# Triangle attention followed by a windowed Hilbert-order selective scan

A Trainium2 kernel in Tile, and a series of changes to it. Each change is traced through the code, then its result is given.

The kernel normalises the image, runs row attention with a triangle bias into `x1_d`, then runs a selective scan over bands of windows and writes the sum of its result and `x1_d` to `out`. In the attention loop each step `s` works on several rows at different stages: TensorE writes scores, transposes and projections to PSUM, VectorE and ScalarE evacuate them, and GpSimd builds the bias tiles. The attention pools hold eight PSUM banks in all, and the tiles of tag `m` take turns in one bank. In the scan phase each unit runs one `tensor_tensor_scan`, while `script` entries run at fixed places and the `Filler` places further work between units according to `credit`. Semaphores derived from the tile accesses order the engines, and a slot is handed on only when all accesses to its earlier tile are done.

## The inputs

The reference program's inputs, by name, type and shape:

~~~text
x: float32 [1, 256, 256, 128]
L0_conv_mask: float32 [1, 256, 256]
L0_conv_ln_w: float32 [128]
L0_conv_ln_b: float32 [128]
L0_conv_w_tri: float32 [128, 4]
L0_conv_w_q: float32 [128, 128]
L0_conv_w_k: float32 [128, 128]
L0_conv_w_v: float32 [128, 128]
L0_conv_w_g: float32 [128, 128]
L0_conv_b_g: float32 [128]
L0_conv_w_o: float32 [128, 128]
L0_conv_b_o: float32 [128]
L1_conv_in_proj_w: float32 [512, 128]
L1_conv_conv_w: float32 [256, 1, 3, 3]
L1_conv_conv_b: float32 [256]
L1_conv_x_proj_w: float32 [4, 40, 256]
L1_conv_dt_projs_w: float32 [4, 256, 8]
L1_conv_dt_projs_b: float32 [4, 256]
L1_conv_A_logs: float32 [1024, 16]
L1_conv_Ds: float32 [1024]
L1_conv_ln_w: float32 [256]
L1_conv_ln_b: float32 [256]
L1_conv_out_proj_w: float32 [128, 256]
~~~

## The kernel

This version passes the check below. Parts that the changes do not touch are left out, as marked.

~~~python
import itertools
import math
from contextlib import ExitStack
import numpy as np
import concourse.bass as bass
import concourse.tile as tile
from concourse import mybir
from concourse.masks import make_identity
from concourse._compat import with_exitstack
F32 = mybir.dt.float32
AF = mybir.ActivationFunctionType
ALU = mybir.AluOpType
AX = mybir.AxisListType
PSUM = bass.MemoryType.PSUM
DRAM = bass.MemoryType.DRAM
P = 128
IMG = 256
NT = IMG * IMG
C = 128
NH = 4
HC = 32
DI = 256
NS = 16
DTR = 8
KD = 4
WIN = 8
BW = 64
NSEQ = BW // WIN
SEQ = 2 * WIN * WIN
GS = 4
GT = GS * SEQ
NQ = 4
NBLK = 4
FLOOR = -40.0
CEIL = 40.0
EPS = 1e-5
INF = 1e9
def hilbert_positions():
    def xy2d(n, x, y):
        d = 0
        s = n // 2
        while s > 0:
            rx = 1 if (x & s) > 0 else 0
            ry = 1 if (y & s) > 0 else 0
            d += s * s * ((3 * rx) ^ ry)
            if ry == 0:
# ... lines 47 to 84 left out
):
    nc = tc.nc
    dram = ctx.enter_context(tc.tile_pool(name="dram", bufs=1, space=DRAM))
    xn_d = dram.tile([C, NT], F32, name="xn_d")
    tri_d = dram.tile([NH, IMG, IMG], F32, name="tri_d")
    x1_d = dram.tile([C, NT], F32, name="x1_d")
    nc.scalar.preload_act_table_set("natural_log_exp_and_others")
    const = ctx.enter_context(tc.tile_pool(name="const", bufs=1))
    ident = const.tile([P, P], F32, name="ident")
    make_identity(nc, ident)
    gmat = const.tile([P, P], F32, name="gmat")
    nc.sync.dma_start(out=gmat, in_=group_mean)
    eps = const.tile([P, 1], F32, name="eps")
    nc.vector.memset(eps, EPS)
    one = const.tile([P, 1], F32, name="one")
    nc.vector.memset(one, 1.0)
    stats = const.tile([P, NT // 512, 6], F32, name="stats")
    gn = const.tile([P, 2, 2], F32, name="gn")
    def column(pool, name, src, n=1):
        t = pool.tile([P, n], F32, name=name)
        nc.sync.dma_start(out=t, in_=src)
        return t
    def rsqrt(dst, var):
        nc.scalar.activation(dst, var, AF.Ln, bias=eps)
        nc.scalar.activation(dst, dst, AF.Exp, scale=-0.5)
    def logistic(e):
        nc.scalar.activation(e, e, AF.Exp, scale=-1.0)
        nc.scalar.activation(e, e, AF.Ln, bias=one)
        nc.scalar.activation(e, e, AF.Exp, scale=-1.0)
    def group_norm(which):
        with tc.tile_pool(name=f"gn{which}", bufs=1) as sp, tc.tile_pool(
            name=f"gnp{which}", bufs=1, space=PSUM
        ) as pp:
            mv = sp.tile([P, 2], F32, name="mv")
            nc.vector.bn_aggr(mv, stats.rearrange("p n s -> p (n s)"))
            mg_p = pp.tile([P, 1], F32, name="mg_p")
            nc.tensor.matmul(mg_p, gmat, mv[:, 0:1], start=True, stop=True)
            mg = sp.tile([P, 1], F32, name="mg")
            nc.vector.tensor_copy(mg, mg_p)
            dm = sp.tile([P, 1], F32, name="dm")
            nc.vector.tensor_sub(dm, mv[:, 0:1], mg)
            vv = sp.tile([P, 1], F32, name="vv")
            nc.vector.scalar_tensor_tensor(vv, dm, dm, mv[:, 1:2], ALU.mult, ALU.add)
            vg_p = pp.tile([P, 1], F32, name="vg_p")
# ... lines 129 to 134 left out
    wts = ctx.enter_context(tc.tile_pool(name="wts", bufs=1))
    def late_column(name, src, n):
        t = wts.tile([P, n], F32, name=name)
        nc.scalar.dma_start(out=t, in_=src)
        return t
    win = wts.tile([P, 2 * DI], F32, name="win")
    nc.scalar.dma_start(out=win, in_=in_proj)
    wtap = wts.tile([P, 2, 9], F32, name="wtap")
# ... lines 143 to 146 left out
    wx = wts.tile([P, 2, 2, P], F32, name="wx")
# ... lines 148 to 160 left out
    wdt = wts.tile([P, 2, DI], F32, name="wdt")
# ... lines 162 to 173 left out
    units_at = wts.tile([P, 1], F32, name="units_at")
    nc.vector.tensor_add(units_at, ident[:, DTR : DTR + 1], ident[:, 32 + DTR : 33 + DTR])
    wout = wts.tile([P, 2, C], F32, name="wout")
# ... lines 177 to 183 left out
    dsk = wts.tile([P, 2, KD], F32, name="dsk")
    nc.scalar.dma_start(out=dsk, in_=d_skip)
    dsum = wts.tile([P, 2], F32, name="dsum")
    nc.vector.tensor_reduce(dsum, dsk, AX.X, ALU.add)
    perm = wts.tile([P, 2, P], F32, name="perm")
    permt = wts.tile([P, 2, P], F32, name="permt")
# ... lines 190 to 195 left out
    with tc.tile_pool(name="pmp", bufs=1, space=PSUM) as pp:
        pt_p = pp.tile([P, 2, P], F32, name="pt_p")
# ... lines 198 to 200 left out
        ca_p = pp.tile([P, P], F32, name="ca_p")
        nc.tensor.matmul(ca_p, perm[:, 0], perm[:, 1], start=True, stop=True)
        carry = wts.tile([P, P], F32, name="carry")
        nc.vector.tensor_copy(carry, ca_p)
    zpool = ctx.enter_context(tc.tile_pool(name="zd", bufs=1, space=DRAM))
    bdiag = [
        [
            zpool.tile([NBLK, P, 64, 8], F32, name=f"z{k}{nh}")
# ... lines 209 to 212 left out
    with tc.tile_pool(name="st", bufs=3) as sp:
        CH = 4096
        for i in range(NT // CH):
            xt = sp.tile([P, CH], F32, name="xt")
# ... lines 217 to 222 left out
    with tc.tile_pool(name="lnc", bufs=1) as cp, tc.tile_pool(
        name="lnx", bufs=3
    ) as xp, tc.tile_pool(name="lnt", bufs=3) as tp, tc.tile_pool(
        name="lnp", bufs=2, space=PSUM
    ) as pp:
        avg = cp.tile([P, P], F32, name="avg")
# ... lines 229 to 231 left out
        wt = cp.tile([P, NH], F32, name="wt")
        nc.sync.dma_start(out=wt, in_=w_tri)
        zero = cp.tile([P, 512], F32, name="zero")
# ... lines 235 to 241 left out
        CH = 2048
        tri_rows = tri_d.rearrange("h m n -> h (m n)")
        for i in range(NT // CH):
            xt = xp.tile([P, CH], F32, name="xt")
            nc.sync.dma_start(out=xt, in_=x[:, i * CH : (i + 1) * CH])
            xn = xp.tile([P, CH], F32, name="xn")
            tri = tp.tile([NH, CH], F32, name="tri")
            for j in range(CH // 512):
                cols = slice(j * 512, (j + 1) * 512)
                xg = tp.tile([P, 512], F32, name="xg")
                nc.gpsimd.tensor_scalar(xg, xt[:, cols], ga, gb, ALU.mult, ALU.add)
                mean = pp.tile([P, 512], F32, name="mean")
                nc.tensor.matmul(mean, avg, xg, start=True, stop=True)
                xc = tp.tile([P, 512], F32, name="xc")
                nc.vector.tensor_sub(xc, xg, mean)
                sq = tp.tile([P, 512], F32, name="sq")
                nc.scalar.activation(sq, xc, AF.Square)
                var = pp.tile([P, 512], F32, name="var")
                nc.tensor.matmul(var, avg, sq, start=True, stop=True)
                rs = tp.tile([P, 512], F32, name="rs")
# ... lines 262 to 264 left out
                tr = pp.tile([NH, 512], F32, name="tr")
# ... lines 266 to 271 left out
    with tc.tile_pool(name="atc", bufs=1) as cp, tc.tile_pool(
        name="atx", bufs=7
    ) as xp, tc.tile_pool(name="att", bufs=3) as tp, tc.tile_pool(
        name="ats", bufs=8
    ) as wp, tc.tile_pool(name="atps", bufs=1, space=PSUM) as ps_s, tc.tile_pool(
        name="atpt", bufs=1, space=PSUM
    ) as ps_t, tc.tile_pool(name="atpm", bufs=1, space=PSUM) as ps_m, tc.tile_pool(
        name="atpo", bufs=1, space=PSUM
    ) as ps_o:
        wq = cp.tile([P, C], F32, name="wq")
        wk = cp.tile([P, C], F32, name="wk")
        wv = cp.tile([P, C], F32, name="wv")
        wg = cp.tile([P, C], F32, name="wg")
        wo = cp.tile([P, C], F32, name="wo")
# ... lines 286 to 289 left out
        trib = cp.tile([P, NH, 2, IMG], F32, name="trib")
# ... lines 291 to 295 left out
        def side0(name):
            return ps_m.tile([P, 512], F32, name=name, tag="m")
        class Pair:
            def __init__(self, pr):
                self.toks = slice(pr * 512, (pr + 1) * 512)
                self.pr = pr
            def load(self):
                self.xn = xp.tile([P, 512], F32, name="xn")
                nc.sync.dma_start(out=self.xn, in_=xn_d[:, self.toks])
                self.mb = xp.tile([P, 512], F32, name="mb")
                nc.sync.dma_start(
                    out=self.mb, in_=mask[:, self.toks].partition_broadcast(P)
                )
            def load_residual(self):
                self.xr = xp.tile([P, 512], F32, name="xr", bufs=5)
                nc.sync.dma_start(out=self.xr, in_=x[:, self.toks])
            def mask_bias(self):
                nc.gpsimd.tensor_scalar(self.mb, self.mb, -1.0, INF, ALU.add, ALU.mult)
            def queries(self):
                self.q_p = side0("q_p")
                nc.tensor.matmul(self.q_p, wq, self.xn, start=True, stop=True)
            def queries_out(self):
                self.qs = tp.tile([P, 512], F32, name="qs")
                nc.scalar.mul(self.qs, self.q_p, 1.0 / math.sqrt(HC))
            def keys(self):
                self.k_p = side0("k_p")
                nc.tensor.matmul(self.k_p, wk, self.xn, start=True, stop=True)
            def keys_out(self):
                self.ks = tp.tile([P, 512], F32, name="ks")
                nc.scalar.copy(self.ks, self.k_p)
            def values(self):
                self.v_p = side0("v_p")
                for j in range(4):
                    nc.tensor.matmul(
                        self.v_p[:, j * C : (j + 1) * C],
                        self.xn[:, j * P : (j + 1) * P],
                        wv,
                        start=True,
                        stop=True,
                    )
            def values_out(self):
                self.vs = tp.tile([P, 2, 2, C], F32, name="vs", bufs=4)
                nc.scalar.copy(self.vs.rearrange("p r n c -> p (r n c)"), self.v_p)
            def gates(self):
                self.g_p = side0("g_p")
                nc.tensor.matmul(self.g_p, wg, self.xn, start=True, stop=True)
            def gates_out(self):
                self.gate = tp.tile([P, 512], F32, name="gate")
                nc.vector.tensor_scalar(self.gate, self.g_p, bg, FLOOR, ALU.add, ALU.max)
            def shares(self):
                self.rd_p = side0("rd_p")
                for r in range(2):
                    wide = rows[2 * self.pr + r].wide
                    for mc in range(2):
                        at = r * IMG + mc * P
                        nc.tensor.transpose(
                            self.rd_p[:, at : at + P],
                            wide[:, mc].rearrange("p h c -> p (h c)"),
                            ident,
                        )
            def shares_out(self):
                nc.vector.tensor_mul(self.gate, self.gate, self.rd_p)
            def gather(self):
                self.og = tp.tile([P, 512], F32, name="og")
                nc.vector.tensor_mul(self.og, self.o_p, self.gate)
            def project(self):
                self.y_p = ps_o.tile([P, 512], F32, name="y_p", tag="o")
                nc.tensor.matmul(self.y_p, wo, self.og, start=True, stop=True)
            def project_out(self):
                nc.vector.scalar_tensor_tensor(
                    self.xr, self.y_p, bo, self.xr, ALU.add, ALU.add
                )
            def store(self):
                nc.vector.bn_stats(stats[:, self.pr, :], self.xr)
                nc.sync.dma_start(out=x1_d[:, self.toks], in_=self.xr)
        class Row:
            def __init__(self, pair, r):
                self.pair, self.r = pair, r
                self.row = slice(r * IMG, (r + 1) * IMG)
                self.at = [None, None]
                self.nmax = [None, None]
                self.aT_p = [None] * NH
                self.aT = [None] * NH
            def bias(self):
                self.tm = wp.tile([P, 2 * NH, IMG], F32, name="tm", bufs=3)
                nc.gpsimd.tensor_add(
                    self.tm,
                    trib.rearrange("p h m n -> p (h m) n"),
                    self.pair.mb[:, self.row].unsqueeze(1).to_broadcast([P, 2 * NH, IMG]),
                )
            def scores(self):
                self.sc = [
                    ps_s.tile([P, 2, 2, IMG], F32, name=f"sc{hp}") for hp in range(2)
                ]
                for mc in range(2):
                    m0 = self.r * IMG + mc * P
                    for h in range(NH):
                        nc.tensor.matmul(
                            self.sc[h // 2][:, h % 2, mc, :],
                            self.pair.qs[h * HC : (h + 1) * HC, m0 : m0 + P],
                            self.pair.ks[h * HC : (h + 1) * HC, self.row],
                            start=True,
                            stop=True,
                        )
            def add(self, hp):
                self.at[hp] = wp.tile([P, 4, IMG], F32, name="at")
                nc.vector.tensor_add(
                    self.at[hp],
                    self.sc[hp].rearrange("p h m n -> p (h m) n"),
                    self.tm[:, 4 * hp : 4 * hp + 4],
                )
            def peak(self, hp):
                self.nmax[hp] = wp.tile([P, 4], F32, name="nmax")
                nc.vector.tensor_reduce(
                    self.nmax[hp], self.at[hp], AX.X, ALU.max, negate=True
                )
            def exps(self, hp, js):
                if hp == 0 and js[0] == 0:
                    self.den = wp.tile([P, NH, 2], F32, name="den")
                for j in js:
                    nc.scalar.activation(
                        self.at[hp][:, j, :],
                        self.at[hp][:, j, :],
                        AF.Exp,
                        bias=self.nmax[hp][:, j : j + 1],
                        accum_out=self.den[:, 2 * hp + j // 2, j % 2 : j % 2 + 1],
                    )
            def invert(self):
                self.rden = wp.tile([P, NH, 2], F32, name="rden")
                nc.vector.reciprocal(self.rden, self.den)
            def widen(self):
                self.wide = wp.tile([P, 2, NH, HC], F32, name="wide", bufs=4)
                nc.gpsimd.tensor_copy(
                    self.wide,
                    self.rden.rearrange("p h m -> p m h")
                    .unsqueeze(3)
                    .to_broadcast([P, 2, NH, HC]),
                )
            def turn(self, hp):
                for hh in range(2):
                    h = 2 * hp + hh
                    aT_p = ps_t.tile([P, 2, IMG], F32, name=f"aT_p{hh}")
                    for n in range(2):
                        for mc in range(2):
                            nc.tensor.transpose(
                                aT_p[:, n, mc * P : (mc + 1) * P],
                                self.at[hp][:, 2 * hh + mc, n * P : (n + 1) * P],
                                ident,
                            )
                    self.aT_p[h] = aT_p
            def turn_out(self, hp):
                for hh in range(2):
                    h = 2 * hp + hh
                    self.aT[h] = tp.tile([P, 2, IMG], F32, name=f"aT{h}")
                    if hh == 0:
                        nc.vector.tensor_copy(self.aT[h], self.aT_p[h])
                    else:
                        nc.scalar.copy(self.aT[h], self.aT_p[h])
            def mix(self):
                pair = self.pair
                if self.r == 0:
                    pair.o_p = ps_o.tile([P, 512], F32, name="o_p", tag="o")
                for n in range(2):
                    for h in range(NH):
                        base = h * HC
                        nc.tensor.matmul(
                            pair.o_p[base : base + HC, self.row],
                            pair.vs[:, self.r, n, base : base + HC],
                            self.aT[h][:, n, :],
                            start=(n == 0),
                            stop=(n == 1),
                        )
        pairs = [Pair(pr) for pr in range(n_pairs)]
        rows = [Row(p, r) for p in pairs for r in range(2)]
        def pick(items, i):
            return items[i] if 0 <= i < len(items) else None
        with tc.manual_schedule():
            for pair in pairs[0:4]:
                pair.load()
            first = pairs[0]
            first.mask_bias()
            rows[0].bias()
            rows[1].bias()
            first.queries()
            first.queries_out()
            first.keys()
            first.keys_out()
            rows[0].scores()
            first.values()
            first.values_out()
            for s in range(n_rows + 4):
                sg, odd = divmod(s, 2)
                now, nxt, mid, old = (
                    pick(rows, s),
                    pick(rows, s + 1),
                    pick(rows, s - 2),
                    pick(rows, s - 3),
                )
                ahead, behind, done = (
                    pick(pairs, sg + 1),
                    pick(pairs, sg - 1),
                    pick(pairs, sg - 2),
                )
                if not odd:
                    if sg + 4 < n_pairs:
                        pairs[sg + 4].load()
                    if behind:
                        behind.load_residual()
                    if ahead:
                        ahead.mask_bias()
                if s + 2 < n_rows:
                    rows[s + 2].bias()
                if old:
                    old.mix()
                if now:
                    now.add(0)
                    now.peak(0)
                if mid:
                    mid.turn(0)
                if now:
                    now.exps(0, [0])
                if done and not odd:
                    done.gather()
                if mid:
                    mid.turn_out(0)
                if now:
                    now.exps(0, [1, 2, 3])
                if odd and behind:
                    behind.shares()
                if not odd and behind:
                    behind.gates()
                    behind.gates_out()
                if now:
                    now.add(1)
                if mid:
                    mid.turn(1)
                    mid.turn_out(1)
                if now:
                    now.peak(1)
                if odd and behind:
                    behind.shares_out()
                if not odd and ahead:
                    ahead.queries()
                    ahead.queries_out()
                if not odd and done:
                    done.project()
                    done.project_out()
                if now:
                    now.exps(1, [0, 1, 2, 3])
                if nxt:
                    nxt.scores()
                if odd and ahead:
                    ahead.values()
                    ahead.values_out()
                if not odd and ahead:
                    ahead.keys()
                    ahead.keys_out()
                if odd and done:
                    done.store()
                if not odd and behind:
                    logistic(behind.gate)
                if 0 <= s - 1 < n_rows:
                    rows[s - 1].invert()
                    rows[s - 1].widen()
    ga, gb = group_norm(1)
    one_p = ctx.enter_context(tc.tile_pool(name="one", bufs=1))
    two_p = ctx.enter_context(tc.tile_pool(name="two", bufs=2))
    thr_p = ctx.enter_context(tc.tile_pool(name="thr", bufs=3))
    for_p = ctx.enter_context(tc.tile_pool(name="for", bufs=4))
    cdr = ctx.enter_context(tc.tile_pool(name="cd", bufs=3, space=DRAM))
    ps_x = ctx.enter_context(tc.tile_pool(name="psx", bufs=2, space=PSUM))
    ps_y = ctx.enter_context(tc.tile_pool(name="psy", bufs=1, space=PSUM))
    ps_a = ctx.enter_context(tc.tile_pool(name="psa", bufs=1, space=PSUM))
    ps_b = ctx.enter_context(tc.tile_pool(name="psb", bufs=1, space=PSUM))
    x1_i = x1_d.rearrange("c (y x) -> c y x", x=IMG)
    out_i = out.rearrange("c (y x) -> c y x", x=IMG)
    da_tiles = [one_p.tile([P, GS, NQ, SEQ], F32, name=f"da{i}") for i in range(3)]
    da_edge = [None] * 3
    def side(name):
        return ps_a.tile([P, 512], F32, name=name, tag="a")
    def fill(name):
        return ps_b.tile([P, 512], F32, name=name, tag="b")
    class Band:
        def __init__(self, index):
            wr, cb_ = divmod(index, IMG // BW)
            self.x0 = cb_ * BW
            self.y0 = [hf * (IMG // 2) + wr * WIN for hf in range(2)]
            self.xct = [None, None]
            self.gated = None
            self.ysb = {}
        def load(self):
            x0 = self.x0
            self.xg = xg = two_p.tile([P, WIN + 2, 2, BW + 2], F32, name="xg")
# ... lines 589 to 606 left out
        def normalise(self):
            for t in self.inner:
                yield 0
                nc.scalar.activation(t, t, AF.Identity, bias=gb, scale=ga)
        def expand(self):
            flat = self.xg.rearrange("p y f x -> p (y f x)")
            n = flat.shape[-1] // 3
            self.xin = one_p.tile([P, 2, WIN + 2, 2, BW + 2], F32, name="xin")
# ... lines 615 to 630 left out
        def tap(self, g, dh, tap):
            dy, dx = divmod(tap, 3)
            x0 = g * GS * WIN + dx
            scaled = thr_p.tile([P, GS, SEQ], F32, name="tap")
# ... lines 635 to 646 left out
        def conv(self, g):
            self.xct[g] = two_p.tile([P, GS, DI], F32, name="xct")
            yield 0
            scaled = self.tap(g, 0, 0)
            for dh in range(2):
# ... lines 652 to 669 left out
                e = two_p.tile([P, 512], F32, name="e")
# ... lines 671 to 683 left out
        def finish(self, g):
            if self.gated is None:
                self.gated = one_p.tile([P, 2, NSEQ, SEQ], F32, name="gated")
            for s2 in range(GS // 2):
# ... lines 688 to 702 left out
                e = two_p.tile([P, 512], F32, name="e")
                nc.vector.tensor_scalar(e, z_p, FLOOR, None, ALU.max)
                st = two_p.tile([P, 2, 6], F32, name="st")
                mv = two_p.tile([P, 2, 2], F32, name="mv")
# ... lines 707 to 712 left out
                rs = two_p.tile([P, 2], F32, name="rs")
                rsqrt(rs, mv[:, :, 1])
                neg = two_p.tile([P, 2], F32, name="neg")
                nc.scalar.activation(neg, rs, AF.Copy, scale=-1.0)
                nb = two_p.tile([P, 2], F32, name="nb")
                for j in range(2):
                    nc.scalar.activation(
                        nb[:, j : j + 1],
                        mv[:, j, 0:1],
                        AF.Identity,
                        scale=neg[:, j : j + 1],
                    )
                yield 0
                nc.vector.tensor_mul(e, e, z_p)
                yn = one_p.tile([P, 2, DI], F32, name="yn")
                for j in range(2):
                    nc.scalar.activation(
# ... lines 730 to 732 left out
                        bias=nb[:, j : j + 1],
                        scale=rs[:, j : j + 1],
                    )
                yield 256
                w_p = fill("w_p")
                for dh in range(2):
                    for j in range(2):
# ... lines 740 to 743 left out
                        )
                yield 0
                for dh in range(2):
                    half = w_p[:, dh * DI : (dh + 1) * DI]
                    nc.scalar.activation(
# ... lines 749 to 751 left out
                        bias=lb1[:, dh : dh + 1],
                        scale=lw1[:, dh : dh + 1],
                    )
                yield 0
                nc.vector.tensor_mul(
                    self.gated[:, :, s : s + 2].rearrange("p d s l -> p d (s l)"),
                    w_p.rearrange("p (d l) -> p d l", d=2),
                    e.rearrange("p (d l) -> p d l", d=2),
                )
        def store(self):
            cols = slice(self.x0, self.x0 + BW)
            res = one_p.tile([P, 2, WIN, BW], F32, name="res")
            for hf, y0 in enumerate(self.y0):
                nc.sync.dma_start(out=res[:, hf], in_=x1_i[:, y0 : y0 + WIN, cols])
            for hf, y0 in enumerate(self.y0):
                for dh in range(2):
                    yield 512
                    if dh == 0:
                        o_p = fill("o_p1")
                    nc.tensor.matmul(
                        o_p,
                        wout[:, dh, :],
                        self.gated[:, dh].rearrange(
                            "p s (y f x) -> p f y s x", f=2, y=WIN
                        )[:, hf],
                        start=(dh == 0),
                        stop=(dh == 1),
                    )
                rf = res[:, hf].rearrange("p y x -> p (y x)")
                yield 0
                nc.vector.tensor_add(rf, rf, o_p)
                nc.sync.dma_start(out=out_i[:, y0 : y0 + WIN, cols], in_=res[:, hf])
    def token_blocks(t):
        return t.rearrange("c (h s t) -> c h s t", h=2, s=GS)
    def token_order(t):
        return t.rearrange("c (s h t) -> c h s t", h=2, s=GS)
    class Job:
        def __init__(self, band, g, o):
            self.band, self.g, self.o = band, g, o
            self.dt = [[None] * 2, [None] * 2]
            self.du = [[None] * 2, [None] * 2]
            self.dut = [None, None]
            self.diag = {}
            self.cc = {}
        def u_mm(self, dh):
            self.u_p = side("u_p")
            u_v = token_blocks(self.u_p)
            for s in range(GS):
                nc.tensor.matmul(
                    u_v[:, :, s],
                    self.band.xct[self.g][:, s, dh * P : (dh + 1) * P],
                    perm[:, self.o],
                    start=True,
                    stop=True,
                    is_transpose=True,
                )
        def u_ev(self, dh):
            if dh == 0:
                self.u = one_p.tile([P, 2, GT], F32, name="u")
            nc.scalar.copy(self.u[:, dh], self.u_p)
            if self.o == 0:
                if dh == 0:
                    self.skip = one_p.tile([P, 2, GS, SEQ], F32, name="skip")
# ... lines 815 to 820 left out
        def xd_mm(self, dh):
            if dh == 0:
                self.xd_p = side("xd_p")
            nc.tensor.matmul(
                self.xd_p,
                wx[:, dh, self.o],
                self.u[:, dh],
                start=(dh == 0),
                stop=(dh == 1),
            )
        def xd_ev(self):
            self.xd = one_p.tile([P, GT], F32, name="xd")
            nc.scalar.activation(self.xd, self.xd_p, AF.Identity, bias=units_at)
        def bt_mm(self):
            self.c_d = cdr.tile([2 * NS, GT], F32, name="c_d")
# ... lines 836 to 847 left out
        def bt_ev(self):
            self.bt = two_p.tile([P, NBLK, 2, NS], F32, name="bt")
            nc.scalar.copy(
                self.bt.rearrange("p b k n -> p (b k n)"), self.bt_p[:, 0 : NBLK * 32]
            )
# ... lines 853 to 868 left out
        def diag_load(self, back, nh):
            t = two_p.tile([P, NBLK, 64, 8], F32, name="diag")
            nc.sync.dma_start(
                out=t, in_=bdiag[self.o + 2 * back][nh].rearrange("b p t n -> p b t n")
            )
            self.diag[back, nh] = t
        def cc_load(self, back, q):
            t = thr_p.tile([P, NQ, GS, SEQ], F32, name="cc")
            r = back * NS + q * NQ
            nc.sync.dma_start(
                out=t.rearrange("p n s t -> p n (s t)"),
                in_=self.c_d[r : r + NQ].partition_broadcast(P),
            )
            self.cc[back, q] = t
        def dt_mm(self, back, dh):
            self.dt_p = side("dt_p")
            rows = slice(32 * back, 32 * back + DTR + 1)
            nc.tensor.matmul(
                token_order(self.dt_p),
                wdt[rows, self.o, dh * P : (dh + 1) * P],
                token_blocks(self.xd[rows]),
                start=True,
                stop=True,
            )
        def dt_act(self, back, dh):
            self.sp = sp = one_p.tile([P, GT], F32, name="sp")
            nc.scalar.activation(sp, self.dt_p, AF.Exp)
            nc.scalar.activation(sp, sp, AF.Ln, bias=one)
        def dt_max(self, back, dh):
            dt = two_p.tile([P, GT], F32, name=f"dt{dh}")
            nc.vector.scalar_tensor_tensor(
                dt, self.sp, CEIL, self.dt_p, ALU.min, ALU.max
            )
            self.dt[back][dh] = dt
        def du_mul(self, back, dh):
            du = two_p.tile([P, GT], F32, name=f"du{dh}", bufs=1)
            nc.gpsimd.tensor_mul(
                token_blocks(du),
                token_order(self.dt[back][dh]),
                token_blocks(self.u[:, dh]),
            )
            self.du[back][dh] = du
        def dut_mm(self, back, p):
            self.dut_p = side("dut_p")
            for dh in range(2):
                for h in range(2):
                    nc.tensor.transpose(
                        self.dut_p[:, h * DI + dh * P : h * DI + (dh + 1) * P],
                        self.du[back][dh][:, (2 * h + p) * P : (2 * h + p + 1) * P],
                        ident,
                    )
        def dut_ev(self, back, p):
            if p == 0:
                self.dut[back] = two_p.tile([P, 2, 2, DI], F32, name="dut")
            nc.scalar.copy(
                self.dut[back][:, p].rearrange("p h d -> p (h d)"), self.dut_p
            )
        def carry_in(self):
            if self.o == 1:
                self.y_p = ps_y.tile([P, GS, DI], F32, name="y_p")
                before = self.band.ysb[self.g, 0]
                for p in range(2):
                    nc.tensor.matmul(
                        self.y_p[:, 2 * p : 2 * p + 2].rearrange("p s d -> p (s d)"),
                        carry,
                        before[:, 2 * p : 2 * p + 2].rearrange("p s d -> p (s d)"),
# ... lines 935 to 938 left out
        def add_skip(self, dh):
            if self.o == 0:
                for s in range(GS):
                    nc.tensor.matmul(
                        self.y_p[:, s, dh * P : (dh + 1) * P],
                        self.skip[:, dh, s],
                        ident,
                        start=False,
                        stop=False,
                        is_transpose=True,
                        skip_group_check=True,
                    )
        def script(self):
            skipped = 256 * (1 - self.o)
            return {
                0: [(512, lambda: self.dt_mm(1, 0)), (0, lambda: self.diag_load(0, 1))],
                1: [(0, lambda: self.dt_act(1, 0))],
                2: [(0, lambda: self.dt_max(1, 0))],
                4: [(512, lambda: self.dt_mm(1, 1))],
                5: [(0, lambda: self.dt_act(1, 1)), (skipped, lambda: self.add_skip(0))],
                6: [(0, lambda: self.dt_max(1, 1))],
                7: [(skipped, lambda: self.add_skip(1))],
                8: [(0, lambda: self.diag_load(1, 0))],
                11: [(256, lambda: self.dut_mm(1, 0))],
                12: [(0, lambda: self.dut_ev(1, 0))],
                13: [(256, lambda: self.dut_mm(1, 1))],
                14: [(0, lambda: self.dut_ev(1, 1))],
                16: [(0, lambda: self.diag_load(1, 1))],
            }
        def own_script(self):
            return {
                7: [(256, lambda: self.u_mm(0))],
                8: [(0, lambda: self.u_ev(0))],
                9: [(256, lambda: self.u_mm(1))],
                10: [(0, lambda: self.u_ev(1))],
                15: [(512, lambda: self.xd_mm(0))],
                16: [(512, lambda: self.xd_mm(1))],
                17: [(0, lambda: self.xd_ev())],
                18: [(128, lambda: self.bt_mm())],
                19: [(0, lambda: self.bt_ev())],
                20: [(512, lambda: self.dt_mm(0, 0)), (0, lambda: self.spread())],
                21: [(0, lambda: self.dt_act(0, 0))],
                22: [(0, lambda: self.dt_max(0, 0))],
                23: [(512, lambda: self.dt_mm(0, 1))],
                24: [(0, lambda: self.dt_act(0, 1)), (0, lambda: self.diag_load(0, 0))],
                25: [(0, lambda: self.dt_max(0, 1))],
                28: [(256, lambda: self.dut_mm(0, 0))],
                29: [(0, lambda: self.dut_ev(0, 0))],
                30: [(256, lambda: self.dut_mm(0, 1))],
                31: [(0, lambda: self.dut_ev(0, 1))],
            }
        def pool_script(self):
            return {3: lambda: self.du_mul(1, 0), 7: lambda: self.du_mul(1, 1)}
        def own_pool_script(self):
            return {23: lambda: self.du_mul(0, 0), 26: lambda: self.du_mul(0, 1)}
    class Unit:
        def __init__(self, job, back, q, dh, p):
            self.job, self.back, self.q, self.dh, self.p = job, back, q, dh, p
# ... lines 997 to 1014 left out
        def input(self):
# ... lines 1016 to 1018 left out
            self.b_p = b_p = ps_x.tile([P, 2, NQ, SEQ], F32, name="b_p")
# ... lines 1020 to 1029 left out
        def scan(self, index):
            self.h = h = for_p.tile([P, 2, NQ, SEQ], F32, name="h", bufs=6)
            da = da_tiles[index % 3][:, 2 * self.p : 2 * self.p + 2]
            out_, d0, d1 = (
                t.rearrange("p s n t -> p (s n t)") for t in (h, da, self.b_p)
            )
            if self.back:
                out_, d0, d1 = out_[:, ::-1], d0[:, ::-1], d1[:, ::-1]
            nc.vector.tensor_tensor_scan(
                out=out_, data0=d0, data1=d1, initial=0.0, op0=ALU.mult, op1=ALU.add
            )
        def weigh(self):
            cc = self.job.cc[self.back, self.q][:, :, 2 * self.p : 2 * self.p + 2]
            nc.gpsimd.tensor_mul(self.h, self.h, cc.rearrange("p n s t -> p s n t"))
        def reduce(self):
            job, p = self.job, self.p
            first = job.o == 0 and self.back == 0 and self.q == 0 and self.dh == 0
            if first and p == 0:
                job.y_p = ps_y.tile([P, GS, DI], F32, name="y_p")
            last = self.back == 1 and self.q == NS // NQ - 1 and self.dh == 1
            for s in range(2):
                for j in range(NQ):
                    nc.tensor.matmul(
                        job.y_p[:, 2 * p + s, self.dh * P : (self.dh + 1) * P],
                        self.h[:, s, j],
                        ident,
                        start=(first and s == 0 and j == 0),
                        stop=(last and s == 1 and j == NQ - 1),
                        is_transpose=True,
                        skip_group_check=True,
                    )
        def keep(self):
            job = self.job
            if self.back == 1 and self.q == NS // NQ - 1 and self.dh == 1 and self.p == 1:
                ysb = two_p.tile([P, GS, DI], F32, name=f"ysb{job.o}", bufs=1)
                job.band.ysb[job.g, job.o] = ysb
                for p in range(2):
                    nc.scalar.copy(
                        ysb[:, 2 * p : 2 * p + 2].rearrange("p s d -> p (s d)"),
                        job.y_p[:, 2 * p : 2 * p + 2].rearrange("p s d -> p (s d)"),
                    )
    def run(*parts):
        for part in parts:
            for _ in part:
                pass
    n_bands = IMG // 2 // WIN * (IMG // BW)
    bands = [Band(i) for i in range(n_bands)]
    jobs = [Job(b, g, o) for b in bands for g in range(NSEQ // GS) for o in range(2)]
    units = [
# ... lines 1079 to 1088 left out
    class Filler:
        def __init__(self, parts):
            self.parts = parts
            self.at = 0
            self.next = None
        def cost(self, place):
            while self.next is None and self.at < len(self.parts):
                start, part = self.parts[self.at]
                if place is not None and place < start:
                    return None
                self.next = next(part, None)
                if self.next is None:
                    self.at += 1
            return self.next
        def run(self):
            self.next = next(self.parts[self.at][1], None)
            if self.next is None:
                self.at += 1
        def run_all(self):
            while self.cost(None) is not None:
                self.run()
    rate, cap, slack = 340, 700, 200
    with tc.manual_schedule():
# ... lines 1112 to 1124 left out
        def load(band):
            yield 0
            band.load()
# ... lines 1128 to 1143 left out
        filler = Filler(parts)
        credit = 0
        for i, unit in enumerate(units):
            j, place = divmod(i, per_job)
# ... lines 1148 to 1150 left out
            if i + 1 < len(units):
                units[i + 1].input()
            if place == 2 and j:
                units[i - 3].keep()
            unit.scan(i // 2)
# ... lines 1156 to 1158 left out
            unit.weigh()
            credit = min(credit + rate, cap)
            if place == 3 and job.o == 1:
                credit -= 1024
                job.carry_in()
            if i % 2 and i >= 3:
                units[i - 3].reduce()
                units[i - 2].reduce()
            calls = job.script().get(place, [])
            if j + 1 < len(jobs):
                calls = calls + jobs[j + 1].own_script().get(place, [])
            for cost, call in calls:
                credit -= cost
                call()
            c = i // 4
            if i % 4 == 0 and c + 2 < len(quads):
                quad, back, q = quads[c + 2]
                quad.cc_load(back, q)
            cost = filler.cost(i)
            if cost == 0:
                filler.run()
                cost = filler.cost(i) if i % 2 else None
            if cost and credit >= cost - slack:
                credit -= cost
                filler.run()
        for unit in units[-2:]:
# ... lines 1185 to 1188 left out
def kernel(**inputs):
# ... lines 1190 to 1195 left out
    def halves(v):
        return np.moveaxis(v.reshape(*v.shape[:-1], 2, P), -1, 0)
# ... lines 1198 to 1226 left out
    for name, v in given.items():
        v = np.ascontiguousarray(v)
        arrays[f"in_{name}_dram"] = v
        args.append(
            nc.dram_tensor(
# ... lines 1232 to 1234 left out
    args.append(nc.dram_tensor("out_0_dram", (C, NT), F32, kind="ExternalOutput").ap())
# ... lines 1236 to 1241 left out
~~~

## The check

Each version is built for the chip and then run in the instruction-level simulator with its race detector on. The run must end, and the outputs must be finite and agree with the reference within bounds. A version can fail by a data race (a PSUM bank conflict among them), a semaphore race, a deadlock, NaN or inf, wrong values, a read of memory that it has not written, or a refusal by the build. The simulator fills memory that was never written with NaN and refuses most reads of bytes that still belong to an earlier tile. Tile gives a tile its slot at its first write; tiles of one tag take their slots in the order in which the code first writes them, while other ready work may be reordered; a deadlock over slots is found when the kernel is built.

## Change 1, to the kernel above

~~~diff
--- before.py
+++ after.py
@@ -880,17 +880,20 @@
                 in_=self.c_d[r : r + NQ].partition_broadcast(P),
             )
             self.cc[back, q] = t
-        def dt_mm(self, back, dh):
+        def dt_mm(self, dh, p):
             self.dt_p = side("dt_p")
-            rows = slice(32 * back, 32 * back + DTR + 1)
-            nc.tensor.matmul(
-                token_order(self.dt_p),
-                wdt[rows, self.o, dh * P : (dh + 1) * P],
-                token_blocks(self.xd[rows]),
-                start=True,
-                stop=True,
-            )
-        def dt_act(self, back, dh):
+            for back in range(2):
+                rows = slice(32 * back, 32 * back + DTR + 1)
+                nc.tensor.matmul(
+                    self.dt_p[:, back * 2 * SEQ : (back + 1) * 2 * SEQ].rearrange(
+                        "c (s h t) -> c h s t", h=2, s=2
+                    ),
+                    wdt[rows, self.o, dh * P : (dh + 1) * P],
+                    token_blocks(self.xd[rows])[:, :, 2 * p : 2 * p + 2],
+                    start=True,
+                    stop=True,
+                )
+        def dt_act(self, dh, p):
             self.sp = sp = one_p.tile([P, GT], F32, name="sp")
             nc.scalar.activation(sp, self.dt_p, AF.Exp)
             nc.scalar.activation(sp, sp, AF.Ln, bias=one)
~~~

The change gives `dt_mm` and `dt_act` the parameters `(dh, p)` and makes `dt_mm` fill `dt_p` with both directions for two of the four sequences. Two things are to be checked: whether `dt_max` reads `dt_p` and `sp`, and `du_mul` the `dt` made from them, in the layout that `dt_mm` writes, and whether the arguments in `script` and `own_script` carry the meaning that the new signatures give them.

`dt_mm` now puts direction 0 in columns 0–255 of `dt_p` and direction 1 in 256–511. `dt_max` works element by element, and `du_mul` reads the result through `token_order`, as four sequences of one direction, so half of each `dt` tile is the other direction's.

`self.dt_mm(1, 0)` stood for `back` 1, `dh` 0 and now selects `dh` 1, `p` 0. Both faults spoil values, but a third is met first.

`rows` covers partitions 0–8 in the first trip and 32–40 in the second, so the two matmuls use different row tiles. The Trainium skill (TensorE: Matmul & The Clock Gate) has such matmuls running concurrently, about 4 ns apart. Both write all 128 partitions of `dt_p`, one 2 KiB bank of 512 fp32 columns, from one queue with no wait between. The Trainium skill (PSUM — Partial Sum Buffer) says that different row tiles cannot access one bank at the same time and that software must order them. The two writes race in the first call, before values are compared.

Verdict: it fails with a data race.

Result: the version failed with a data race.

~~~text
PsumBankConflict: PSUM bank conflict (core 0): PE WRITE(dt_p_26488) and the earlier PE WRITE(dt_p_26488) both use PSUM bank 6, partitions 0-31, and nothing orders them: the earlier instruction is PE instruction #10212 and engine PE is only synchronized with PE instructions through #10211. PSUM collision: two Tensor Engine matmuls from different row tiles (stationary operands at SBUF partitions 0 and 32, tiling mode 32x128) write the same PSUM bank quadrant (partitions 0-127 and 0-127) without ordering. The PE array runs different row tiles of one tiling mode concurrently; on trn2 this is NRT error 1004 (PSUM_COLLISION) at 4 or more fp32 columns per matmul and silently wrong sums at 1-2 columns. Order the two with a semaphore wait, or put them on different banks. (neuron-cc's scheduler fences such pairs, in a pass concourse does not run; Tile serializes the accesses to each PSUM bank.)
[cut]
~~~

## Change 2, to the kernel above

~~~diff
--- before.py
+++ after.py
@@ -14,6 +14,7 @@
 PSUM = bass.MemoryType.PSUM
 DRAM = bass.MemoryType.DRAM
 P = 128
+LOG = []
 IMG = 256
 NT = IMG * IMG
 C = 128
@@ -359,7 +360,7 @@
                 self.og = tp.tile([P, 512], F32, name="og")
                 nc.vector.tensor_mul(self.og, self.o_p, self.gate)
             def project(self):
-                self.y_p = ps_o.tile([P, 512], F32, name="y_p", tag="o")
+                self.y_p = side0("y_p")
                 nc.tensor.matmul(self.y_p, wo, self.og, start=True, stop=True)
             def project_out(self):
                 nc.vector.scalar_tensor_tensor(
~~~

The change takes `y_p` in `project` from `side0`, so from slot `m` of `ps_m` instead of slot `o` of `ps_o`, and adds an empty list `LOG`. Two things are to be checked: whether `project_out` reads `y_p` before `k_p` or any later tile is written to slot `m`, and whether `gather` reads each `o_p` before the next `mix` takes slot `o`.

Slot `m` is one 2 KiB bank, since `ps_m` has `bufs=1`. In an even step its writers come in the order `gates`, `queries`, `project`, `keys`, and each is followed by its own `_out` reader before the next is called. In an odd step `shares` and `shares_out` precede `values` and `values_out`. `project_out`, the line after `project`, reads `y_p`, and `k_p` is first written only when that read is done. `project` itself waits for `queries_out`, or for an earlier reader of the slot when `ahead` is empty, and these also stand earlier. Every wait for the slot points backwards in the code, so no circle forms.

Slot `o` now serves `o_p` alone. `old` is `pick(rows, s - 3)`, so row 0 of pair p is mixed at step 2p+3 and row 1 at 2p+4. `done` is pair p at 2p+4 too, and `done.gather()` follows `old.mix()` there. The next `o_p` is first written at 2p+5, after that read. The pools still need 4 + 2 + 1 + 1 = 8 banks, and `LOG = []` issues no instruction.

Verdict: it passes the check.

Result: the version passed the check.

## Change 3, on top of change 2

This one passes the check and is taken as given; later changes start from it.

~~~diff
--- before.py
+++ after.py
@@ -14,7 +14,6 @@
 PSUM = bass.MemoryType.PSUM
 DRAM = bass.MemoryType.DRAM
 P = 128
-LOG = []
 IMG = 256
 NT = IMG * IMG
 C = 128
~~~

## Change 4, on top of change 3

~~~diff
--- before.py
+++ after.py
@@ -454,7 +454,7 @@
             def mix(self):
                 pair = self.pair
                 if self.r == 0:
-                    pair.o_p = ps_o.tile([P, 512], F32, name="o_p", tag="o")
+                    pair.o_p = ps_o.tile([P, 512], F32, name="o_p")
                 for n in range(2):
                     for h in range(NH):
                         base = h * HC
@@ -514,8 +514,11 @@
                     mid.turn(0)
                 if now:
                     now.exps(0, [0])
-                if done and not odd:
-                    done.gather()
+                if done:
+                    if odd:
+                        done.project_out()
+                    else:
+                        done.gather()
                 if mid:
                     mid.turn_out(0)
                 if now:
~~~

The change gives `o_p` its own default tag in `ps_o` and adds a call of `done.project_out()` in odd steps, beside the one after `project` in even steps. Two things are to be checked: whether every `project_out` reads `y_p` before `k_p` takes slot `m`, and whether `xr` receives `y_p` and `bo` exactly once before `store`.

At the even step 2p+4 `done` is pair p: `project` writes `y_p` to slot `m`, `project_out` reads it, and `keys` comes later in the step. At the odd step 2p+5 `sg` is still p+2, so `done` is pair p again and the added call reads `y_p` a second time. A slot is released only after all accesses to its tile, so the first write of `k_p` waits for this second read. Between the two reads VectorE has `invert`, which reads `den` from step 2p+3, and `add(0)` and `peak(0)`, whose `scores` were issued before `keys`. No circle closes, and `y_p` is intact at both reads.

`project_out` updates `self.xr` in place, adding `y_p` and `bo`. `load_residual` put x there, so `xr` is x + y_p + bo after step 2p+4 and x + 2 * (y_p + bo) after the added call. `done.store()` stands further down in the odd step, so `bn_stats` and the DMA to `x1_d` take the doubled term for every pair. `Band.store` adds `x1_i` to its result, and `out` carries the error.

Verdict: it gives wrong values.

Result: the version gave wrong values.

~~~text
output 0 (1, 256, 256, 128): relative error 1.938e-01 (under 2e-2 is asked for); farthest at (0, 167, 30, 25): 3.1923367977142334 for 1.475105881690979
~~~
